# A change to a kernel

A Trainium2 kernel in raw Bass. Each change is traced through the code before it is run; then its result is given, and at the end why.

## The inputs

The reference program's inputs, by name, type and shape:

~~~text
x: float32 [1, 1024, 128]
ctx_768: float32 [1, 6404, 96]
L0_xattn_Wq: float32 [128, 128]
L0_xattn_bq: float32 [128]
L0_xattn_Wk: float32 [96, 128]
L0_xattn_bk: float32 [128]
L0_xattn_Wv: float32 [96, 128]
L0_xattn_bv: float32 [128]
L0_ffn_Wg: float32 [8, 128]
L0_ffn_ln_scale: float32 [8, 128]
L0_ffn_ln_bias: float32 [8, 128]
L0_ffn_W1: float32 [8, 128, 32]
L0_ffn_b1: float32 [8, 32]
L0_ffn_W2: float32 [8, 32, 128]
L0_ffn_b2: float32 [8, 128]
L1_xattn_Wq: float32 [128, 512]
L1_xattn_Wk: float32 [96, 512]
L1_xattn_Wv: float32 [96, 512]
L1_xattn_Wo: float32 [512, 128]
L1_xattn_bo: float32 [128]
L1_ffn_gw: float32 [128, 32]
L1_ffn_gb: float32 [32]
L1_ffn_w1: float32 [32, 128, 64]
L1_ffn_b1: float32 [32, 64]
L1_ffn_w3: float32 [32, 128, 64]
L1_ffn_b3: float32 [32, 64]
L1_ffn_w2: float32 [32, 64, 128]
L1_ffn_b2: float32 [32, 128]
L1_ffn_sw1: float32 [128, 128]
L1_ffn_sb1: float32 [128]
L1_ffn_sw3: float32 [128, 128]
L1_ffn_sb3: float32 [128]
L1_ffn_sw2: float32 [128, 128]
L1_ffn_sb2: float32 [128]
~~~

## The kernel

This version passes the check below. Parts that the changes do not touch are left out, as marked.

~~~python
from contextlib import ExitStack
import concourse.bass as bass
from concourse import mybir
F32 = mybir.dt.float32
F32R = mybir.dt.float32r
BF16 = mybir.dt.bfloat16
U32 = mybir.dt.uint32
ALU = mybir.AluOpType
ACT = mybir.ActivationFunctionType
AX = mybir.AxisListType.X
P = 128
TOK = 1024
# ... lines 13 to 16 left out
CD = 96
KT = 126
TILES = 51
# ... lines 20 to 25 left out
HEADS = 8
HD = 64
# ... lines 28 to 47 left out
FIRST_PAIRS, FIRST_KP = ((0, 1), (2, 3), (6, 7)), 4
GT = 4
GROUPS_H = -(-TILES // GT)
STEPS = TT // 2
TWO_STEPS = GROUPS_H // 2 * STEPS
FIRST_STEPS = TWO_STEPS + STEPS
KEYS_AT = (3, 6, 8, 10, 13, 15, 18, 20, 22, 24)
QUERIES_FIRST = (16, 21)
LOWEST = -3.0e38
EARLY = (3, 3, 5)
# ... lines 58 to 66 left out
RING = 16
AHEAD = RING - 1
PROBS = 2 * GT
LAST_ROWS = KEYS - (TILES - 1) * KT
def group_tiles(c):
    return min(GT, TILES - c * GT)
def rows_of(t):
    return LAST_ROWS if t == TILES - 1 else KT
def block_tiles(b):
    return range(b * GT, b * GT + group_tiles(b))
def projected_in(h, b):
    group = GROUPS_H * h + b + AHEAD
    return group if group < GROUPS_H * HEADS else None
def group_parts(g):
    n = group_tiles(g % GROUPS_H)
# ... lines 82 to 90 left out
def key_bank(g):
    return FIRST_KP + g % 2 if g < EARLY[0] else FIRST_KP
def steps_in(h, b):
    group = GROUPS_H * h + b + AHEAD - 1
    if group >= GROUPS_H * HEADS:
        return [], [], []
    steps = [group * STEPS + i for i in range(STEPS)]
    middle = [GROUPS_H * STEPS + b] if h == 0 and b < STEPS else []
# ... lines 99 to 103 left out
def by_vector(h, t):
    return h == HEADS - 1 or t % GT == GT - 1
def vector_done(h, t):
    before = h * (TILES // GT)
    return before + (max(t, 1) if h == HEADS - 1 else (t + 1) // GT)
def vector_adds(h, t):
    before = h * (TILES // GT)
    return before + (max(t, 1) if h == HEADS - 1 else t // GT + 1)
def build_program(nc, x, ctx_rows, ctx_t, a_wq, a_bq, a_wkt, a_bk, a_wv, a_bv,
# ... lines 113 to 116 left out
    with ExitStack() as ctx:
# ... lines 118 to 126 left out
        ps = ctx.enter_context(nc.psum_tensor("ps", [P, 8, HALF], F32))
# ... lines 128 to 154 left out
        wv1_f = v_mem[0:CD, 2 * TOK:2 * TOK + HEADS * HD]
# ... lines 156 to 159 left out
        in_x, in_a, in_wv, in_f0, in_c, in_f1 = (sem(f"in_{n}") for n in ("x", "a", "wv", "f0", "c", "f1"))
# ... lines 161 to 169 left out
        a_q, a_qsb, a_qhi, a_qlo, a_rows, a_chi, a_clo, a_wvs, a_qcopy, a_acczero, a_o, a_out, a_rsum, a_x = (
# ... lines 171 to 178 left out
        ring_rows = sem("ring_rows")
        c_qproj, c_qhi, c_qlo, c_qlow, c_kp, c_khi, c_kfull = (
            sem(f"c_{n}") for n in ("qproj", "qhi", "qlo", "qlow", "kp", "khi", "kfull"))
        a_ones = sem("a_ones")
        c_klo_first, c_klo = sem("c_klo_first"), sem("c_klo")
# ... lines 184 to 210 left out
        pmax, pmin, qmax, qmin, keep = (over_ctx(TT, GROUPS) for _ in range(5))
        x3_t = over_ctx(TOK)
        with ExitStack() as first:
# ... lines 214 to 223 left out
            wv1_hi = sb_a("wv1_hi", [P, HEADS * HD], F32R)
# ... lines 225 to 254 left out
        rows_hi, rows_lo = (w[0:KT, 0:CH * P].rearrange("p (j c) -> p j c", j=CH)[:, :, 0:CD + 1] for w in (wv1_hi, wv1_lo))
        with ExitStack() as second:
            def sb_b(name, shape, dt=F32):
                return second.enter_context(nc.sbuf_tensor(name, shape, dt))
            ring = sb_b("ring", [P, RING, GT, 2, KT], F32R)
# ... lines 260 to 263 left out
            chunk_max = sb_b("chunk_max", [P, 2, TT, GROUPS_H])
# ... lines 265 to 289 left out
        def f32(ap):
            return ap.bitcast(F32)
# ... lines 292 to 295 left out
        def context_lo(eng, first, end, done):
            part = slice(first, end)
            eng.wait_ge(a_chi, (end - 1) // CHUNKS + 1)
            eng.tensor_tensor(keys_hl[0:CD, part, 1, :], ctx_f.rearrange("p (n k) -> p n k", k=KT)[:, part, :],
                              f32(keys_hl[0:CD, part, 0, :]), ALU.subtract).then_inc(done, 1)
# ... lines 301 to 305 left out
        def _(sp):
# ... lines 307 to 311 left out
            for q in range(CH):
                part = slice(q * CHUNKS * KT, (q + 1) * CHUNKS * KT)
                sp.dma_start(ctx_f[:, part], ctx_t[:, part]).then_inc(in_ctx[q], 16)
                if q == 0:
                    sp.dma_start(wv1_f, c_wv_in).then_inc(in_wv, 16)
# ... lines 317 to 345 left out
            def next_weights(h):
                sp.wait_ge(c_qproj, 2 * (h - 1))
                sp.dma_start(wq1[:, h % 2, :], c_wq_in[h]).then_inc(c_wq[h % 2], 16)
                sp.wait_ge(c_kp, GROUPS_H * (h - 1))
# ... lines 350 to 383 left out
        def _(pool):
# ... lines 385 to 401 left out
            pool.wait_ge(ln_out, TT)
            context_lo(pool, 0, CLO_FIRST, a_clo)
            pool.wait_ge(a_wvs, 1)
            pool.wait_ge(a_clo, 1)
            pool.tensor_tensor(wv1_lo[0:CD, :], wv1_f, f32(wv1_hi[0:CD, :]), ALU.subtract).then_inc(a_wvs, 1)
            pool.wait_ge(a_wvs, 2)
            context_lo(pool, CLO_FIRST, CHUNKS, a_clo)
            for q in range(1, CH):
                pool.wait_ge(a_clo, q + 1)
                context_lo(pool, q * CHUNKS, (q + 1) * CHUNKS, a_clo)
            pool.wait_ge(a_clo, CH + 1)
            pool.wait_ge(a_qhi, 2)
            pool.tensor_copy(q_shift[0:CD, :], f32(q_max[0:CD, :])).then_inc(a_qcopy, 1)
            pool.wait_ge(a_qcopy, 1)
            pool.tensor_copy(q_pad[0:CD, :], f32(q_max[0:CD, :])).then_inc(a_qcopy, 1)
            pool.wait_ge(a_qcopy, 2)
            pool.wait_ge(a_qlo, 1)
            pool.tensor_tensor(q_all[0:CD, :], q_raw, f32(q_max[0:CD, :]), ALU.subtract).then_inc(a_qlo, 1)
            pool.memset(f32(keys_hl[CD:P, :, 1, :]), 0.0).then_inc(a_rows, 1)
            pool.wait_ge(a_rows, 6)
            pool.memset(f32(keys_hl[CD:CD + 1, TILES - 1, 1, PAD_AT:KT]), 1.0).then_inc(a_rows, 1)
            pool.wait_ge(a_qlo, 2)
            with pool.Fori(0, CHUNKS) as g:
                k1 = pool.snap(g + 1)
                for j in range(CH):
                    pool.wait_ge(a_rhi[j], k1)
                    pool.wait_ge(a_lo[(j - 1) % CH], k1 if j else g)
                    pool.tensor_tensor(rows_lo[:, j, :], vslot[:, j, 0:CD + 1], f32(rows_hi[:, j, :]),
                                       ALU.subtract).then_inc(a_lo[j], 1)
            pool.wait_ge(attended[CH - 1], CHUNKS)
            pool.memset(f32(q_low[0:HD, :, :]), 0.0).then_inc(ring_rows, 1)
# ... lines 433 to 439 stand in the diff
                    pool.tensor_tensor(x_tok[:, :, :], x_tok[:, :, :], bo1[:, :].unsqueeze(1).to_broadcast([P, TT, D]),
                                       ALU.add).then_inc(c_bo, 1)
                    pool.wait_ge(c_bo, 1)
                if g == AHEAD - 1:
                    pool.memset(f32(ring[0:HD, g:RING, :, 1, :]), 0.0).then_inc(ring_rows, 1)
                    pool.wait_ge(ring_rows, 2 * g + 2)
                    pool.memset(f32(ring[0:TT, g:RING, :, 1, :]), 1.0).then_inc(ring_rows, 1)
                else:
# ... lines 448 to 453 stand in the diff
                    pool.wait_ge(ln_out, 2 * TT)
                pool.tensor_tensor(ring[HD:P, g, 0:n, 1, :], k_full[:, g % 2, 0:n, :], f32(ring[HD:P, g, 0:n, 0, :]),
                                   ALU.subtract).then_inc(c_klo_first, 1)
            def normalize(h):
                pool.wait_ge(c_turn, 80 * h + 80)
                pool.wait_ge(c_acc, h + 1)
                pool.tensor_tensor(acc[:, h % BATCH, :], acc[:, h % BATCH, :], spread_sums[:, h % 2, :],
                                  ALU.mult).then_inc(c_rden, 1)
            def queries_lo(h, half):
                raw = spread_sums[half * HD:(half + 1) * HD, (h + 1) % 2, :]
                pool.wait_ge(c_kept, queries_kept(h))
                if half == 0:
                    pool.wait_ge(c_qhi, 2 * h + 2)
                    hi = q_heads[0:HD, h % 3, cols(half)]
                else:
                    pool.wait_ge(c_qlow, h + 1)
                    hi = q_low[HD:P, h % 3, cols(half)]
                pool.tensor_tensor(q_heads[HD:P, h % 3, cols(half)], raw, f32(hi), ALU.subtract).then_inc(c_qlo, 1)
            for h in range(HEADS):
                sums = psums[:, h % 2, :]
                for t in range(1, TILES):
                    if t == 4 * GT + 2 and h:
                        pool.wait_ge(c_sum, adds_to(h, t - 1))
                        normalize(h - 1)
                        pool.wait_ge(c_rden, 2 * h)
                    if t in (8 * GT, 10 * GT) and h + 2 < HEADS:
                        half = (t // GT - 8) // 2
                        pool.wait_ge(c_sum, adds_to(h, t - 1))
                        queries_lo(h + 2, half)
                        pool.wait_ge(c_qlo, 2 * (h + 2) + half + 1)
                    n, r = TILES * h + t, rows_of(t)
                    width = HALF if by_vector(h, t) else TOK
                    pool.wait_ge(c_exped, 2 * n + 2)
                    if t == 1:
                        if h >= 2:
                            pool.wait_ge(c_sums, h - 1)
                        if h == 0:
                            pool.wait_ge(c_klo_first, AHEAD)
# ... lines 492 to 498 left out
                    pool.wait_ge(c_sum, adds_to(h, TILES - 1))
                    pool.wait_ge(c_sumd, vector_done(h, TILES - 1))
                    pool.tensor_tensor(sums[:, HALF:TOK], sums[:, HALF:TOK], psums_v[:, h % 2, :], ALU.add).then_inc(c_sum, 1)
            pool.wait_ge(c_attended, TILES * HEADS)
            pool.wait_ge(c_sum, adds_to(HEADS - 1, TILES - 1))
            pool.memset(f32(spread1[2 * E1:3 * E1, :, :]), 0.0).then_inc(g_b2, 1)
            pool.wait_ge(g_b2, 2)
            pool.tensor_tensor(b2_parts[2 * E1:3 * E1, :], b2_1[:, :], f32(b2_parts[0:E1, :]), ALU.subtract).then_inc(g_b2, 1)
            pool.wait_ge(g_b2, 3)
            for m in range(PAIRS1):
                pool.wait_ge(g_whi, m + 1)
                pool.tensor_tensor(w_parts[:, m % W_SLOTS, 1, :], pair_w[:, m, 0:2 * P], f32(w_parts[:, m % W_SLOTS, 0, :]),
                                   ALU.subtract).then_inc(g_wlo, 1)
        @block.scalar
        def _(act):
            def std_of(n, twice=False):
                act.wait_ge(ln_var, n + 1)
                if twice:
                    act.activation(std[:, :], mean_var[:, :, 1], ACT.Sqrt, bias=eps2_col[:, :],
                                   scale=1.0 + EPS).then_inc(ln_std, 1)
                else:
                    act.activation(std[:, :], mean_var[:, :, 1], ACT.Sqrt, bias=eps_col[:, :]).then_inc(ln_std, 1)
            def turned(n, dst):
                act.wait_ge(tr_psum, 2 * n + 1)
                act.copy(dst[:, 0:HALF], ps[:, 6, :]).then_inc(tr_act, 1)
            act.wait_ge(consts, 4)
            act.activation(first_std[:, :], zero_col[:, :], ACT.Sqrt, bias=eps_col[:, :])
            std_of(0)
            turned(0, xn_t)
            def context_hi(q):
                part = slice(q * CHUNKS, (q + 1) * CHUNKS)
                act.wait_ge(in_ctx[q], 16)
# ... lines 531 to 541 stand in the diff
                act.wait_ge(a_vproj[j], g + 1)
                if g:
                    act.wait_ge(a_vout[j], 16 * g)
                act.copy(v_stage[:, j, :], ps[0:KT, 4 + j, :]).then_inc(a_vevac[j], 1)
                if n in (1, 5):
                    context_hi(n // 4 + 1)
            act.activation(first_std[:, :], zero_col[:, :], ACT.Exp)
            def exp0(jj, kv, kp):
                act.wait_ge(a_padd[jj], kp)
                act.wait_ge(a_plo0[jj], kp)
                for half in range(2):
                    u = 2 * jj + half
                    act.wait_ge(scored[u], kv)
                    act.activation(probs0[:, jj, cols(half)], ps[0:KT, u, :], ACT.Exp, scale=float(D) ** -0.5)
            def exp0_hi(jj, kv, kp):
                for half in range(2):
                    u = 2 * jj + half
                    act.wait_ge((a_av0, attended)[half][(jj - 1) % CH], kv if jj else kp)
                    act.activation(p_hi[:, cols(half)], ps[0:KT, u, :], ACT.Exp,
                                   scale=float(D) ** -0.5).then_inc(exped[u], 1)
            def exp_tiles(k, k1, k2):
                exp0(1, k1, k)
                exp0_hi(0, k1, k)
                exp0(2, k1, k)
                exp0_hi(1, k1, k)
                if k2 is not None:
                    exp0(0, k2, k1)
                exp0_hi(2, k1, k)
            exp0(0, 1, 0)
            with act.Fori(0, CHUNKS - 1) as g:
                exp_tiles(g, act.snap(g + 1), act.snap(g + 2))
# ... lines 573 to 583 stand in the diff
                         ps[HD:P, key_bank(g), 0:n * KT].rearrange("p (n k) -> p n k", k=KT)).then_inc(c_kfull, 1)
            act.wait_ge(in_f0, 16 * 9)
            act.copy(spread0_r[:, :, :], spread0[:, :, :]).then_inc(f_w, 1)
            for j in range(CH):
                act.wait_ge(a_vout[j], 16 * CHUNKS)
            k_first(0)
            std_of(1, twice=True)
            for g in range(1, EARLY[0]):
                k_first(g)
            turned(1, xn_t)
            for g in range(EARLY[0], EARLY[1]):
                k_first(g)
            act.wait_ge(f_biassb, 1)
            for n in range(2 * G0):
                g, half = n // 2, n % 2
                if n == 2:
                    act.wait_ge(f_pe, PE_MASK)
                    for part in range(2):
                        ins = act.copy(mask_r[:, cols(part)], ps[0:E0, B_MASK[part], :])
                    ins.then_inc(f_masktsb, 1)
                act.wait_ge(f_pe, PE_HIDDEN[n])
                act.activation(hid0[:, g, cols(half)], ps[:, B_HIDDEN[n], :], ACT.Gelu, bias=hb0[:, g:g + 1]).then_inc(f_gelu, 1)
            for g in range(EARLY[1], EARLY[2] - 1):
                k_first(g)
            std_of(2)
            k_first(EARLY[2] - 1)
            turned(2, xn_t)
            def q_hi(h, half, bank):
                act.wait_ge(c_qproj, 2 * h + half + 1)
                act.copy(q_heads[:, h % 3, cols(half)], ps[:, bank, :]).then_inc(c_qhi, 1)
            def q_rows(h):
                act.wait_ge(c_qhi, 2 * h + 2)
                act.copy(q_low[HD:P, h % 3, :], f32(q_heads[0:HD, h % 3, :])).then_inc(c_qlow, 1)
            def k_hi_parts(g, bank):
                act.wait_ge(c_kp, g + 1)
                for part, tiles in group_parts(g):
                    for half in range(2):
                        ins = act.copy(ring[half * HD:(half + 1) * HD, g % RING, tiles, 0, :],
                                       ps[part * HD:(part + 1) * HD, bank, 0:(tiles.stop - tiles.start) * KT]
                                       .rearrange("p (n k) -> p n k", k=KT))
                ins.then_inc(c_khi, 1)
            def acc_out(h):
                act.wait_ge(c_attended, TILES * (h + 1))
                if h >= BATCH:
                    act.wait_ge(c_out, 1)
                act.copy(acc[:, h % BATCH, :], ps[:, B_ACC, :]).then_inc(c_acc, 1)
            def sums_out(h):
                act.wait_ge(c_sums, h + 1)
                act.copy(spread_sums[:, h % 2, :], ps[:, B_SUMS[h], :]).then_inc(c_kept, 1)
            def queries_out(h):
                act.wait_ge(c_qproj, 2 * h + 2)
                if h >= 3:
                    act.wait_ge(c_rden, 2 * (h - 2))
                act.copy(spread_sums[:, (h + 1) % 2, :], ps[:, B_QUERIES, :]).then_inc(c_kept, 1)
            def queries_hi(h, low):
                act.wait_ge(c_kept, queries_kept(h))
                for half in range(2):
                    dst = q_low[HD:P, h % 3, cols(half)] if low else q_heads[0:HD, h % 3, cols(half)]
                    ins = act.copy(dst, spread_sums[half * HD:(half + 1) * HD, (h + 1) % 2, :])
                    if not low:
                        ins.then_inc(c_qhi, 1)
                if low:
                    ins.then_inc(c_qlow, 1)
            for half in range(2):
                q_hi(0, half, FIRST_PAIRS[2][half])
            q_rows(0)
            for n in range(FIRST_STEPS):
                if n < TWO_STEPS:
                    first = FIRST_PAIRS[2 * n % 3][0]
                    act.wait_ge(c_max, 4 * n + 2)
                    if n >= 2:
# ... lines 655 to 661 stand in the diff
            act.activation(first_std[:, :], zero_col[:, :], ACT.Exp)
            def exps(h, t):
                n, r = TILES * h + t, rows_of(t)
                if t % GT == 0:
                    h0, t0 = divmod(n + len(block_tiles(t // GT)) - 1 - PROBS, TILES)
                    if h0 < 0:
                        act.wait_ge(c_klo_first, AHEAD)
                    else:
                        act.wait_ge(c_sum, adds_to(h0, t0))
                        if vector_done(h0, t0):
                            act.wait_ge(c_sumd, vector_done(h0, t0))
                for half in range(2):
                    u = 2 * n + half
                    act.wait_ge(c_scored, u + 1)
                    act.activation(probs[0:r, n % PROBS, cols(half)], ps[0:r, score_bank(t, half), :], ACT.Exp,
                                   scale=float(HD) ** -0.5).then_inc(c_exped, 1)
            for h in range(HEADS):
                for b in range(GROUPS_H):
                    if b == 0 and h:
                        acc_out(h - 1)
                    for t in block_tiles(b):
                        exps(h, t)
                    g = projected_in(h, b)
                    if g is not None:
                        k_hi_parts(g, B_KEYS)
                    if b == 1 and h:
                        sums_out(h - 1)
                    if b == QUERIES_AT and h + 2 < HEADS:
                        queries_out(h + 2)
                    if b in (QUERIES_AT + 1, QUERIES_AT + 2) and h + 2 < HEADS:
                        queries_hi(h + 2, b == QUERIES_AT + 2)
            acc_out(HEADS - 1)
            def w_hi(m):
# ... lines 695 to 697 left out
                act.copy(w_parts[:, m % W_SLOTS, 0, :], pair_w[:, m, 0:2 * P]).then_inc(g_whi, 1)
            act.wait_ge(in_f1, 16 * 5)
            act.copy(spread1[0:2 * E1, :, :], spread_raw[0:2 * E1, :, :])
            for part in range(2):
                ins = act.copy(b2_parts[part * E1:(part + 1) * E1, :], b2_1[:, :])
# ... lines 703 to 708 left out
            act.copy(x_hi[:, 0:HALF], ps[:, B_TURN, :]).then_inc(g_xhi, 1)
            act.wait_ge(tr_psum, 8)
            act.copy(xn_t[:, HALF:TOK], ps[:, B_TURN + 1, :]).then_inc(tr_act, 1)
            act.copy(x_hi[:, HALF:TOK], ps[:, B_TURN + 1, :]).then_inc(g_xhi, 1)
# ... lines 713 to 723 left out
            def gates_out(half):
                for part in (0, 2):
                    act.copy(cw_parts[part * E1:(part + 1) * E1, cols(half)],
                             ps[0:E1, B_CHOICE + half, :]).then_inc(g_cwtsb, 1)
            for k in range(ITEMS):
                silu_of(k)
                if k < AHEAD_UP:
                    act.copy(gate_way[:, k, :], ps[:, UP_BANKS[up_set(k)][1], :]).then_inc(g_out, 1)
# ... lines 732 to 738 left out
        def _(dve):
            def layernorm(n, src, dst):
# ... lines 741 to 753 left out
                for t in range(TT):
                    dve.tensor_scalar(dst[:, t, :], src[:, t, :], mean_var[:, t, 0:1], rstd[:, t:t + 1],
                                      ALU.subtract, ALU.mult).then_inc(ln_out, 1)
# ... lines 757 to 791 left out
            def probs_lo(j, k1):
                for half in range(2):
                    dve.wait_ge(exped[2 * j + half], k1)
                    dve.tensor_tensor(p_lo[:, cols(half)], probs0[:, j, cols(half)], f32(p_hi[:, cols(half)]),
                                      ALU.subtract).then_inc((a_plo0, a_padd)[half][j], 1)
# ... lines 797 to 863 left out
            def q_lo(h, half, bank):
                dve.wait_ge(c_qhi, 2 * h + half + 1)
                q = q_heads[HD:P, h % 3, cols(half)]
                dve.tensor_tensor(q, ps[HD:P, bank, :], f32(q), ALU.subtract).then_inc(c_qlo, 1)
            def k_lo(g, bank):
                dve.wait_ge(c_khi, g + 1)
                for part, tiles in group_parts(g):
                    rows = slice(part * HD, (part + 1) * HD)
                    ins = dve.tensor_tensor(ring[HD:P, g % RING, tiles, 1, :],
                                            ps[rows, bank, 0:(tiles.stop - tiles.start) * KT]
                                            .rearrange("p (n k) -> p n k", k=KT),
                                            f32(ring[rows, g % RING, tiles, 0, :]), ALU.subtract)
                ins.then_inc(c_klo, 1)
            def maxima(step, count, banks):
                g, i = step // STEPS, 2 * (step % STEPS)
                h, c = divmod(g, GROUPS_H)
                dve.wait_ge(c_max, 2 * count + 2)
                dve.tensor_reduce(chunk_max[:, h % 2, i:i + 2, c], ps[:, banks[0]:banks[1] + 1, 0:group_tiles(c) * KT], AX,
                                  ALU.max).then_inc(c_reduced, 1)
            def row_maxima(h, count):
                dve.wait_ge(c_reduced, count)
                groups = chunk_max[:, h % 2, :, :] if h else chunk_max[:, 0, :, 0:GROUPS_H:2]
# ... lines 886 to 907 left out
                for half in range(2):
                    tiles = slice(half * (TT // 2), (half + 1) * (TT // 2))
                    ins = dve.tensor_tensor(x_tok[:, tiles, :],
                                            ps[:, PAIRS[1][half], :].rearrange("p (t d) -> p t d", d=D),
                                            x_tok[:, tiles, :], ALU.add)
                ins.then_inc(c_x, 1)
            def add_last_output():
                dve.wait_ge(c_rden, 2 * HEADS - 1)
                for t in range(TT):
                    u, half = divmod(t, 2)
                    t = half * (TT // 2) + u
                    dve.wait_ge(c_out, 3 + u // 2)
                    ins = dve.scalar_tensor_tensor(out=x_tok[:, t, :], in0=ps[:, LAST_OUT[u // 2][half], tile_cols(u)],
                                                   scalar=rden[:, t:t + 1], in1=x_tok[:, t, :], op0=ALU.mult, op1=ALU.add)
                ins.then_inc(c_x, 1)
            def first_maxima(n):
                dve.wait_ge(c_max, 4 * n + 4 if n < TWO_STEPS else 2 * (n + TWO_STEPS) + 2)
                c, i = 2 * (n // STEPS), 2 * (n % STEPS)
                if n >= TWO_STEPS:
                    first = FIRST_PAIRS[(n + TWO_STEPS) % 3][0]
                    dve.tensor_reduce(chunk_max[:, 0, i:i + 2, c], ps[:, first:first + 2, 0:group_tiles(c) * KT], AX,
                                      ALU.max).then_inc(c_reduced, 1)
                else:
                    dve.wait_ge(c_over, n + 1)
                    for half in range(2):
                        extra = beyond[:, n % 2, half, :]
                        dve.tensor_tensor_reduce(out=extra, in0=ps[:, FIRST_PAIRS[(2 * n + 1) % 3][half], 0:GT * KT], in1=extra,
                                                 scale=1.0, scalar=LOWEST, op0=ALU.add, op1=ALU.max,
                                                 accum_out=chunk_max[:, 0, i + half, c:c + 1]).then_inc(c_reduced, 1)
            for half in range(2):
                dve.wait_ge(c_qhi, half + 1)
# ... lines 939 to 946 stand in the diff
            shift(0, B_AUX)
            def add_rows(h, t):
                n, r = TILES * h + t, rows_of(t)
                first = 1 if h == HEADS - 1 else GT - 1
                sums, new = psums_v[:, h % 2, :], probs[0:KT, n % PROBS, HALF:TOK]
                dve.wait_ge(c_exped, 2 * n + 2)
                if t > first:
                    dve.wait_ge(c_sumd, vector_adds(h, t) - 1)
                    dve.tensor_tensor(sums[0:r, :], sums[0:r, :], new[0:r, :], ALU.add).then_inc(c_sumd, 1)
                    return
                if h >= 2:
                    dve.wait_ge(c_sums, h - 1)
                if h < HEADS - 1:
                    dve.tensor_copy(sums, new).then_inc(c_sumd, 1)
                else:
                    dve.tensor_tensor(sums, probs[0:KT, (n - 1) % PROBS, HALF:TOK], new, ALU.add).then_inc(c_sumd, 1)
            count = GROUPS_H * STEPS
            for h in range(HEADS):
                for b in range(GROUPS_H):
                    before, middle, behind = steps_in(h, b)
                    for k, step in enumerate(before):
                        maxima(step, count + k, PAIRS[k])
                    if h == HEADS - 1:
                        for t in block_tiles(b)[:2]:
                            if t:
                                add_rows(h, t)
                    if (h, b) == (BATCH, BATCH_AT):
                        add_outputs(0)
                    if b == GROUPS_H - 1 and h + 1 < HEADS:
                        shift(h + 1, B_SHIFT)
                    count += len(before)
# ... lines 978 to 987 left out
                    if b == GROUPS_H - 2 and h + 1 < HEADS:
# ... lines 989 to 1003 left out
            for half in range(2):
                dve.wait_ge(g_xhi, half + 1)
                dve.tensor_tensor(x_lo[:, cols(half)], ps[:, B_TURN_V + half, :], f32(x_hi[:, cols(half)]),
                                  ALU.subtract).then_inc(g_xlo, 1)
# ... lines 1008 to 1019 left out
            dve.tensor_tensor(gp, gl, over(gm, TT, E1), ALU.subtract).then_inc(g_exp, 1)
# ... lines 1021 to 1044 left out
            link(dve.tensor_tensor(gp.rearrange("p t (g m) -> p t g m", m=E1 // GROUPS), members,
                                   over(keep, TT, GROUPS, E1 // GROUPS), ALU.subtract))
# ... lines 1047 to 1069 left out
            for half in range(2):
                dve.wait_ge(g_cwtsb, 2 * half + 2)
                dve.tensor_tensor(cw_parts[E1:2 * E1, cols(half)], ps[0:E1, B_CHOICE + half, :],
                                  f32(cw_parts[0:E1, cols(half)]), ALU.subtract).then_inc(g_spread_ready, 1)
            for k in range(2, 4):
                joined(k)
            for j in range(ITEMS - 2):
                weighted(j)
                if j + 4 < AHEAD_UP:
                    joined(j + 4)
                if j + AHEAD_UP < ITEMS:
                    joined(j + AHEAD_UP)
            for half in range(2):
                dve.wait_ge(g_y, ITEMS - 1 + half)
                dve.tensor_scalar(x3_t[:, cols(half)], ps[:, B_Y + half, :], sb2[:, :], None, ALU.add).then_inc(g_fin[half], 1)
        @block.tensor
        def _(pe):
            def turn(n, src, layernorm=None):
                for t in range(TT):
                    if layernorm is not None:
                        pe.wait_ge(ln_out, layernorm * TT + t + 1)
                    ins = pe.transpose(ps[:, 6 + t // 4, tile_cols(t % 4)], src[:, t, :], ident[:, :])
                    if t % 4 == 3:
                        ins.then_inc(tr_psum, 1)
            def idle(n, bank, width=P):
                for _ in range(n):
                    pe.matmul(ps[:, bank, 0:width], ident[:, :], ident[:, 0:width], start=True, stop=True)
            def turn_idling(n, src, layernorm, bank):
                for t in range(TT):
                    pe.wait_ge(ln_out, layernorm * TT + t + 1)
                    ins = pe.transpose(ps[:, 6 + t // 4, tile_cols(t % 4)], src[:, t, :], ident[:, :])
                    if t % 4 == 3:
                        ins.then_inc(tr_psum, 1)
                    if t < TT - 1:
                        idle(1, bank, HD)
            def turned(n):
# ... lines 1106 to 1112 stand in the diff
            pe.wait_ge(in_a, 16 * 6)
            for half in range(2):
                pe.wait_ge((tr_act, tr_dve)[half], 1)
                pe.matmul(ps[:, 3 + half, :], wq0[:, :], xn_t[:, cols(half)], start=True, stop=True).then_inc(a_q, 1)
            for half in range(2):
                pe.wait_ge(a_qsb, half + 1)
                pe.matmul(ps[0:CD + 1, 6 + half, :], wkt0[:, :], q0_t[:, cols(half)], start=True, stop=True).then_inc(a_q, 1)
            def values0(n):
                g, j = divmod(n, CH)
                if n == 0:
                    pe.wait_ge(a_wvs, 2)
                if n in (0, CLO_FIRST, CHUNKS, 2 * CHUNKS):
                    pe.wait_ge(a_clo, (0, CLO_FIRST, CHUNKS, 2 * CHUNKS).index(n) + 1)
                if n == CH - 1:
                    pe.wait_ge(a_qlo, 1)
                if g:
                    pe.wait_ge(a_vevac[j], g)
                v = ps[0:KT, 4 + j, :]
                pe.matmul(v, keys_hl[0:CD, n, 0, :], wv1_hi[0:CD, :], start=True, stop=False)
                pe.matmul(v, keys_hl[0:CD, n, 0, :], wv1_lo[0:CD, :], start=False, stop=False)
                pe.matmul(v, keys_hl[0:CD, n, 1, :], wv1_hi[0:CD, :], start=False, stop=True).then_inc(a_vproj[j], 1)
            pe.wait_ge(a_ones, 2)
            pe.wait_ge(a_rows, 1)
            for g in range(CHUNKS):
                for i in range(TT):
                    if g == 0 and i % (TT // 2) == 0:
                        pe.wait_ge(a_qhi, 2 * i // TT + 1)
                    if i == 0:
                        pe.wait_ge(a_chi, (g * CH + CH - 1) // CHUNKS + 1)
                    pair = (TT * g + i) // 2
                    if i % 2 == 0 and pair >= 2:
# ... lines 1144 to 1149 stand in the diff
                values0(n)
            pe.wait_ge(c_found, 1)
            pe.wait_ge(a_vevac[0], CHUNKS)
            for t in range(TT):
                ins = pe.matmul(ps[CD:CD + 1, B_MAX + t // 4, tile_cols(t % 4)], row_max[:, t:t + 1], neg_ident[:, :],
                                start=True, stop=True)
            ins.then_inc(c_row, 1)
            values0(TILES - 1)
            def scores0(jj, kv, kp, first=False):
                pe.wait_ge(slot_keys[jj], kv)
                for half in range(2):
                    u = 2 * jj + half
                    if first:
                        pe.wait_ge(shifted, half + 1)
                    pe.wait_ge(exped[u], kp)
                    s = ps[0:KT, u, :]
                    pe.matmul(s, kslot[0:CD + 1, jj, 0, :], q_shift[0:CD + 1, cols(half)], start=True, stop=False)
                    pe.matmul(s, kslot[0:CD, jj, 0, :], q_all[0:CD, cols(half)], start=False, stop=False)
                    pe.matmul(s, kslot[0:CD + 1, jj, 1, :], q_pad[0:CD + 1, cols(half)], start=False,
                              stop=True).then_inc(scored[u], 1)
            def attend0(j, k1):
                pe.wait_ge(a_lo[j], k1)
                for half in range(2):
                    o = ps[0:CD + 1, 6 + half, :]
                    pe.wait_ge((a_plo0, a_padd)[half][j], k1)
                    pe.matmul(o, rows_hi[:, j, :], p_hi[:, cols(half)], start=False, stop=False, skip_group_check=True)
                    pe.matmul(o, rows_lo[:, j, :], p_hi[:, cols(half)], start=False, stop=False, skip_group_check=True)
                    pe.matmul(o, rows_hi[:, j, :], p_lo[:, cols(half)], start=False, stop=False,
                              skip_group_check=True).then_inc((a_av0, attended)[half][j], 1)
            pe.wait_ge(a_qlo, 2)
            def chunk0(k, k1, k2):
                scores0(2, k1, k)
                attend0(0, k1)
                if k2 is not None:
                    scores0(0, k2, k1)
                attend0(1, k1)
                if k2 is not None:
                    scores0(1, k2, k1)
                attend0(2, k1)
            scores0(0, 1, 0, first=True)
            scores0(1, 1, 0)
            pe.wait_ge(a_vevac[CH - 1], CHUNKS)
            pe.wait_ge(a_acczero, 1)
            with pe.Fori(0, CHUNKS - 1) as g:
                chunk0(g, pe.snap(g + 1), pe.snap(g + 2))
            chunk0(CHUNKS - 1, CHUNKS, None)
            pe.wait_ge(a_o, 2)
            for t in range(TT):
                ins = pe.matmul(ps[:, t % 4, (t // 4) * 256:(t // 4) * 256 + D + 1], o0[:, tile_cols(t)], wv0[:, :],
                                start=True, stop=True)
            ins.then_inc(a_out, 1)
            def k_proj(g):
                h, c = divmod(g, GROUPS_H)
                if c == 0:
# ... lines 1204 to 1210 stand in the diff
                at, width = c * GT * KT, group_tiles(c) * KT
                pe.matmul(ps[:, key_bank(g), 0:width], wk1[:, h % 2, :], ctx_f[:, at:at + width], start=True,
                          stop=True).then_inc(c_kp, 1)
            pe.wait_ge(f_w, 3)
            pe.wait_ge(consts, 1)
            for g in range(G0):
                ins = pe.matmul(ps[:, B_AUX, g:g + 1], w1b[:, tile_cols(g)], ones[:, 0:1], start=True, stop=True)
            ins.then_inc(f_pe, 1)
            for g in range(EARLY[0]):
                k_proj(g)
            pe.wait_ge(a_x, 1)
            idle(5, B_HIDDEN[2])
            turn_idling(1, xn, 1, B_HIDDEN[2])
            idle(3, B_HIDDEN[2])
            turned(1)
            pe.wait_ge(in_f0, 16 * 9)
            for t in range(TT):
                ins = pe.matmul(ps[:, B_LOGITS, t * E0:(t + 1) * E0], xn_t[:, tile_cols(t)], wgt, start=True, stop=True)
            ins.then_inc(f_pe, 1)
            def hidden(n):
                g, half = n // 2, n % 2
                pe.matmul(ps[:, B_HIDDEN[n], :], w1s[:, tile_cols(g)], xn_t[:, cols(half)], start=True, stop=True).then_inc(f_pe, 1)
            for n in range(2):
                hidden(n)
            for g in range(EARLY[0], EARLY[1]):
                k_proj(g)
            pe.wait_ge(f_step, 5)
            for t in range(TT):
                ins = pe.transpose(ps[0:E0, B_MASK[t // 4], tile_cols(t % 4)], mask0[:, t, :], ident[:, :])
            ins.then_inc(f_pe, 1)
            for n in range(2, 2 * G0):
# ... lines 1242 to 1259 left out
            for g in range(EARLY[1], EARLY[2]):
                k_proj(g)
            idle(4, B_HIDDEN[2])
            turn_idling(2, xn, 2, B_HIDDEN[2])
            idle(3, B_HIDDEN[2])
# ... lines 1265 to 1275 left out
            def k_proj_parts(g, bank):
                h, c = divmod(g, GROUPS_H)
# ... lines 1278 to 1284 left out
            def max_scores(step, banks):
                g, i = step // STEPS, 2 * (step % STEPS)
                h, c = divmod(g, GROUPS_H)
                pe.wait_ge(c_khi, g + 1)
                pe.wait_ge(c_qhi, 2 * h + 2)
                pe.wait_ge(c_qlow, h + 1)
                for half, q in enumerate((q_heads, q_low)):
                    rows = slice(half * HD, (half + 1) * HD)
                    pe.matmul(ps[:, banks[half], 0:group_tiles(c) * KT], q[rows, h % 3, tile_cols(i + half)],
                              ring[rows, g % RING, 0:group_tiles(c), 0, :], start=True, stop=True).then_inc(c_max, 1)
# ... lines 1295 to 1297 left out
            def scores1(h, t, half, reduced):
                n, r = TILES * h + t, rows_of(t)
                g, j = GROUPS_H * h + t // GT, t % GT
                if j == 0 and half == 0:
                    pe.wait_ge(c_khi, g + 1)
                    if g < AHEAD:
                        pe.wait_ge(c_klo_first, g + 1)
                    else:
                        pe.wait_ge(c_klo, g - AHEAD + 1)
# ... lines 1307 to 1315 left out
                elif n >= GT:
# ... lines 1317 to 1323 left out
                if j == 1 and half == 0 and g >= 1:
                    pe.wait_ge(c_klo, min(g, GROUPS_H * HEADS - AHEAD))
                s = ps[0:r, k % BANKS_S, :]
                pe.matmul(s, ring[:, g % RING, j, 0, 0:r], q_heads[:, h % 3, cols(half)], start=True, stop=False)
                pe.matmul(s, ring[:, g % RING, j, 1, 0:r], q_low[:, h % 3, cols(half)], start=False,
# ... lines 1329 to 1371 left out
            pe.wait_ge(ring_rows, 1)
            pe.wait_ge(c_qhi, 2)
            pe.wait_ge(c_qlow, 1)
            def first_products(c, i, banks, q_rows, start, stop):
                pe.wait_ge(c_khi, c + 1)
                for half, q in enumerate(q_rows):
                    rows = slice(half * HD, (half + 1) * HD)
                    ins = pe.matmul(ps[:, banks[half], 0:group_tiles(c) * KT], q[rows, tile_cols(i + half)],
                                    ring[rows, c % RING, 0:group_tiles(c), 0, :], start=start, stop=stop)
                    if stop:
                        ins.then_inc(c_max, 1)
            first_q = q_heads[:, 0, :], q_low[:, 0, :]
            for n in range(FIRST_STEPS):
                c, i = 2 * (n // STEPS), 2 * (n % STEPS)
                if n < TWO_STEPS:
                    banks = FIRST_PAIRS[2 * n % 3]
                    if n == 1:
                        pe.wait_ge(c_qlo, 2)
                    if n >= 2:
                        pe.wait_ge(c_reduced, 2 * n - 2)
                    first_products(c, i, banks, first_q, True, False)
                    if n < 2 * STEPS:
                        pe.wait_ge(c_neg, 1 + i // STEPS)
                    first_products(c + 1, i, banks, (q_neg, q_neg), False, True)
                    if n:
                        pe.wait_ge(c_over, n)
                    first_products(c + 1, i, FIRST_PAIRS[(2 * n + 1) % 3], first_q, True, True)
                else:
                    if n == TWO_STEPS + 1:
                        pe.wait_ge(c_over, TWO_STEPS)
                    else:
                        pe.wait_ge(c_reduced, 2 * TWO_STEPS + {0: -2, 2: 0, 3: 1}[n - TWO_STEPS])
                    first_products(c, i, FIRST_PAIRS[(n + TWO_STEPS) % 3], first_q, True, True)
                if n in KEYS_AT:
                    k_proj(EARLY[2] + KEYS_AT.index(n))
                if n in QUERIES_FIRST:
                    half = QUERIES_FIRST.index(n)
                    if half:
                        pe.wait_ge(c_qlo, 3)
                    q_proj(1, half, B_AUX)
# ... lines 1412 to 1418 stand in the diff
                    before, middle, behind = steps_in(h, b)
                    for k, step in enumerate(before):
                        pe.wait_ge(c_reduced, count + k - 1)
                        if k and h == 0 and b == 0:
                            pe.wait_ge(c_shift, 2)
                        max_scores(step, PAIRS[k])
                    reduced = count + len(before)
                    count = reduced
                    for t in block_tiles(b):
                        for half in range(2):
                            scores1(h, t, half, reduced - len(before) // 2)
                            if b == GROUPS_H - 1 and t % GT == 2 and half == 0 and h + 1 < HEADS:
                                pe.wait_ge(c_exped, 2 * (TILES * h + b * GT) + B_SHIFT + 1)
                                row_shift(h + 1, B_SHIFT)
                        if t % GT == 2:
                            if before:
                                pe.wait_ge(c_reduced, reduced)
                            for step in middle:
                                max_scores(step, PAIRS[1])
                                count += 1
                            if (h, b) == (BATCH, BATCH_AT):
                                pe.wait_ge(c_rden, 2 * BATCH)
                                for done in range(BATCH):
                                    ins = project_out(done, PAIRS[1], done == 0, done == BATCH - 1)
                                ins.then_inc(c_out, 1)
                    for k, step in enumerate(behind):
                        if k == 0:
                            pe.wait_ge(c_exped, 2 * (TILES * h + b * GT) + BANKS_S)
                        elif middle:
                            pe.wait_ge(c_reduced, count)
                        elif (h, b) == (BATCH, BATCH_AT):
# ... lines 1450 to 1472 left out
            def warm(n, bank, width=2 * D):
                for _ in range(n):
# ... lines 1475 to 1620 left out
~~~

## The check

Each version is built for the chip and then run in the instruction-level simulator with its race detector on. The run must end, and the outputs must be finite and agree with the reference within bounds. A version can fail by a data race, a semaphore race, a deadlock, NaN or inf, wrong values, a read of memory that it has not written, or a refusal by the build. The simulator fills memory that was never written with NaN and refuses most reads of bytes that still belong to an earlier tile.

## Change 1, to the kernel above

~~~diff
--- before.py
+++ after.py
@@ -433,7 +433,8 @@
             for g in range(AHEAD):
                 n = group_tiles(g % GROUPS_H)
                 if g:
-                    pool.wait_ge(c_klo_first, g)
+                    pool.wait_ge(c_klo_first, min(g, EARLY[-1]))
+                    pool.wait_ge(ring_rows, 2 * g + 1)
                 if g == EARLY[-1]:
                     pool.wait_ge(ln_out, 3 * TT)
                     pool.wait_ge(in_c, 48)
@@ -448,6 +449,8 @@
                     pool.memset(f32(ring[0:HD, g, :, 1, :]), 0.0).then_inc(ring_rows, 1)
                     pool.wait_ge(ring_rows, 2 * g + 2)
                     pool.memset(f32(ring[0:TT, g, :, 1, :]), 1.0).then_inc(ring_rows, 1)
+                if g >= EARLY[-1]:
+                    continue
                 pool.wait_ge(ring_rows, 2 * g + 3)
                 pool.wait_ge(c_kfull, g + 1)
                 if g == 1:
@@ -531,11 +534,11 @@
                 act.copy(keys_hl[0:CD, part, 0, :],
                          ctx_f.rearrange("p (n k) -> p n k", k=KT)[:, part, :]).then_inc(a_chi, 1)
             context_hi(0)
+            act.wait_ge(in_wv, 16)
+            act.copy(wv1_hi[0:CD, :], wv1_f).then_inc(a_wvs, 1)
             for half in range(2):
                 act.wait_ge(a_q, 3 + half)
                 act.copy(q_max[0:CD + 1, cols(half)], ps[0:CD + 1, 6 + half, :]).then_inc(a_qhi, 1)
-            act.wait_ge(in_wv, 16)
-            act.copy(wv1_hi[0:CD, :], wv1_f).then_inc(a_wvs, 1)
             act.copy(halves(q_raw), ps[0:CD, 6:8, :]).then_inc(a_qlo, 1)
             for n in range(TILES):
                 g, j = divmod(n, CH)
@@ -573,11 +576,13 @@
             exp_tiles(CHUNKS - 1, CHUNKS, None)
             act.wait_ge(attended[CH - 1], CHUNKS)
             act.copy(o0[:, 0:HALF], ps[0:CD + 1, 6, :]).then_inc(a_o, 1)
-            def k_first(g):
+            def k_first(g, by_vector=False):
                 n = group_tiles(g % GROUPS_H)
                 act.wait_ge(c_kp, g + 1)
                 act.copy(ring[:, g, 0:n, 0, :],
                          ps[:, key_bank(g), 0:n * KT].rearrange("p (n k) -> p n k", k=KT)).then_inc(c_khi, 1)
+                if by_vector:
+                    return
                 if g >= 2:
                     act.wait_ge(c_klo_first, g - 1)
                 act.copy(k_full[:, g % 2, 0:n, :],
@@ -655,7 +660,7 @@
                         act.wait_ge(c_reduced, 2 * n - 2)
                     act.activation(beyond[:, n % 2], ps[:, first:first + 2, 0:GT * KT], ACT.Relu).then_inc(c_over, 1)
                 if n in KEYS_AT:
-                    k_first(EARLY[2] + KEYS_AT.index(n))
+                    k_first(EARLY[2] + KEYS_AT.index(n), by_vector=True)
                 if n in QUERIES_FIRST:
                     q_hi(1, QUERIES_FIRST.index(n), B_AUX)
             q_rows(1)
@@ -939,8 +944,15 @@
                 dve.tensor_scalar(q_neg[:, cols(half)], ps[:, FIRST_PAIRS[2][half], :], -1.0, None, ALU.mult).then_inc(c_neg, 1)
             for half in range(2):
                 q_lo(0, half, FIRST_PAIRS[2][half])
+            def k_lo_early(g):
+                n = group_tiles(g % GROUPS_H)
+                dve.wait_ge(c_khi, g + 1)
+                dve.tensor_tensor(ring[HD:P, g, 0:n, 1, :], ps[HD:P, key_bank(g), 0:n * KT].rearrange("p (n k) -> p n k", k=KT),
+                                  f32(ring[HD:P, g, 0:n, 0, :]), ALU.subtract).then_inc(c_klo_first, 1)
             for n in range(FIRST_STEPS):
                 first_maxima(n)
+                if n in KEYS_AT:
+                    k_lo_early(EARLY[2] + KEYS_AT.index(n))
                 if n in QUERIES_FIRST:
                     q_lo(1, QUERIES_FIRST.index(n), B_AUX)
             row_maxima(0, GROUPS_H * STEPS)
@@ -1106,7 +1118,7 @@
                 pe.wait_ge(tr_act, n + 1)
                 pe.wait_ge(tr_dve, n + 1)
             pe.wait_ge(consts, 1)
-            for _ in range(30):
+            for _ in range(19):
                 pe.matmul(ps[:, 5, 0:P], ones[:, :], ones[:, :], start=True, stop=True)
             pe.wait_ge(in_id, 16)
             turn_idling(0, xn, 0, 5)
@@ -1144,6 +1156,8 @@
                         pe.wait_ge(max_reduced, pair - 1)
                     pe.matmul(ps[:, i % 4, 0:CK], q_max[0:CD + 1, tile_cols(i)],
                               keys_hl[0:CD + 1, g * CH:g * CH + CH, 0, :], start=True, stop=True).then_inc(max_scored, 1)
+                    if g == 0 and i in (1, 3, 5):
+                        idle(3, 5)
                     if g and i in (1, 3, 5):
                         values0((g - 1) * CH + i // 2)
             for n in (TILES - 3, TILES - 2):
@@ -1204,7 +1218,9 @@
                     pe.wait_ge(c_wk[h % 2], 16 * (h // 2 + 1))
                 if g == 1:
                     pe.wait_ge(f_biassb, 1)
-                if g >= 1 and key_bank(g) == key_bank(g - 1):
+                if g > EARLY[-1]:
+                    pe.wait_ge(c_klo_first, g)
+                elif g >= 1 and key_bank(g) == key_bank(g - 1):
                     pe.wait_ge(c_kfull, g)
                 elif g >= 2:
                     pe.wait_ge(c_kfull, g - 1)
@@ -1412,7 +1428,7 @@
             pe.wait_ge(c_qlo, 4)
             pe.wait_ge(ring_rows, 2 * AHEAD + 1)
             row_shift(0, B_AUX)
-            pe.wait_ge(c_kfull, AHEAD)
+            pe.wait_ge(c_klo_first, AHEAD)
             count = GROUPS_H * STEPS
             for h in range(HEADS):
                 for b in range(GROUPS_H):
~~~

### Trace

1. Hunks in order.
- Pool group loop: the wait on `c_klo_first` is capped at `min(g, EARLY[-1])`, and a wait `ring_rows` 2g+1 is added.
- Pool: `continue` for g >= 5 drops the `c_kfull` wait and the subtraction into `ring[HD:P, g, 0:n, 1, :]`.
- ACT: the `in_wv` wait and the `wv1_hi` copy move ahead of the two `a_q` waits.
- ACT `k_first`: with `by_vector` it returns before the `k_full` copy and the `c_kfull` increment.
- ACT step loop: groups from `KEYS_AT` pass `by_vector=True`.
- DVE: `k_lo_early` is added. It reads `key_bank(g)` and ring plane 0, writes ring plane 1, and increments `c_klo_first`.
- PE: the warm-up goes from 30 to 19 matmuls in bank 5.
- PE: `idle(3, 5)` is added at g == 0, i in (1, 3, 5), bank 5.
- PE `k_proj`: g > 5 waits `c_klo_first` g.
- PE: before the head loop, `c_klo_first` AHEAD replaces `c_kfull` AHEAD.

2. Constants. TILES 51 and GT 4 give GROUPS_H 13. TT is TOK/P = 8 (turn places 4 transposes in each of 2 banks), so STEPS 4, TWO_STEPS 24, FIRST_STEPS 28. AHEAD is 15. `KEYS_AT` has ten entries, so groups 5 to 14 go to the Vector engine and groups 0 to 4 stay on Pool. 5 + 10 = 15 agrees with AHEAD.

3. `ring_rows`. The `q_low` memset gives 1, and each g adds 2. At g = 1 the new wait is 3, which is 1 + 2. At g = 6 it is 13 = 1 + 12. At g = 14 it is 29; then the wait for 30 and the last memset give 31 = 2*AHEAD+1, PE's value. Pool alone increments and waits before each next increment. The `continue` skips the 2g+3 wait, but the next trip's 2(g+1)+1 is the same number. Closed.

4. Moved `wv1_hi` copy. Its input is `wv1_f`, guarded by `in_wv` 16, whose DMA sits right after the first context part on SP. `a_wvs` becomes 1 from ACT; Pool waits 1, then makes it 2. Nothing before `a_wvs` 1 in the printed Pool block depends on the later `a_qhi` copies: `context_lo` needs `a_chi`, which `context_hi(0)` supplies before the moved lines. No cycle is visible.

5. Warm-up and idle matmuls. Bank 5 is `4 + j` for j = 1, first used by `values0(1)`. At g == 0 no `values0` runs, since `if g and i in (1, 3, 5)` needs g. Score matmuls use banks `i % 4`, the query projection used 3 and 4, and ACT reads 6 and 7 there. PE writes land in issue order according to the Trainium skill's page on PSUM, and the later `start=True` in `values0` replaces the idle values. `ident` was read by the transposes already. Closed.

6. `k_lo_early` operands. Output is `ring[HD:P, g, 0:n, 1, :]`, inputs are `ps[HD:P, 4, 0:n*KT]` and `ring[HD:P, g, 0:n, 0, :]`. All start at partition 64, and one input is in PSUM, which is legal for the Vector engine. Shapes are 64 x n x 126; for g = 12, n = 3, matching `group_tiles`. Plane 0 and the bank are both covered by `c_khi` g+1, incremented by the ACT copy that reads the bank, so ACT and DVE do not overlap in bank 4. Pool's memset touches partitions 0 to 63 only.

7. Does bank 4 get overwritten too early? g = 5: `5 > 5` is false, `key_bank(5) == key_bank(4)`, so the wait is `c_kfull` 5, from `k_first(4)`, the last reader of that bank for group 4. g = 6 waits `c_klo_first` 6. g = 14 waits 14. DVE's increment for g is behind `c_khi` g+1, so its group 6 increment cannot come before `k_proj(6)`. Value 6 thus needs Pool's five and DVE's first. This wait is unambiguous, as are 7 to 15.

8. Deadlock. `k_proj(5)` is at n = 3, `k_proj(6)` at n = 6. DVE does `k_lo_early(5)` after `first_maxima(3)`, which needs `c_max` 16, issued by PE in n = 3 before `k_proj(5)`. PE at n = 6 already waits `c_reduced` 10, that is, both halves of n = 4. Last: `k_proj(14)` at n = 24, `first_maxima(24)` waits 98 = 96 + 2. No cycle.

9. `c_klo_first` has now two incrementing engines: Pool for g = 0 to 4, DVE for g = 5 to 14. Is DVE's first increment ordered after Pool's last ones? Pool's own waits are `pool.wait_ge(c_klo_first, min(g, EARLY[-1]))`: 4 at g = 4, 5 at g = 5 and later.
The chain to DVE's increment is: `dve.wait_ge(c_khi, 6)`, from ACT `k_first(5)`, after `act.wait_ge(c_kp, 6)`, from PE `k_proj(5)`, after `c_kfull` 5, from ACT `k_first(4)`. That one waits `act.wait_ge(c_klo_first, g - 1)` with g = 4, so 3. The chain holds only Pool's groups 0, 1 and 2.

10. Can another printed path carry Pool's groups 3 and 4 to DVE? PE waits `ring_rows` 1 only, met before the Pool loop, plus `c_khi`, `c_kfull`, `c_qhi`, `c_qlow`, `c_qlo`, `c_neg`, `c_over` and `c_reduced`, all fed by ACT and DVE here. `first_maxima` waits `c_max` and `c_over`. `q_hi`, `q_rows` and `q_lo` take nothing from Pool. Some PE and DVE lines between are left out, but no printed line orders it.

11. Consequence with values. Let Pool have completed groups 0 to 3, value 4, with the group 4 subtraction in flight. DVE finishes group 5: the value is 5. Pool's wait for 5 at g = 5, meant for its own group 4, passes on DVE's increment. On another schedule it passes on Pool's own. With Pool delayed further, value 3 plus DVE's one also meets the wait for 4. Thus different increments can meet one wait.

12. Does it damage data? At g = 5 Pool goes on to slot 5 and `x_tok`, not slot 4, and PE reads plane 1 only after 15. No printed line misuses slot 4, so the fault lies in the semaphore rather than in the values. By the usual pace Pool may well be ahead of DVE's n = 3, but no semaphore says so.

13. `c_klo_first` AHEAD before the head loop needs all fifteen, so bank 4 is free and every low plane is written. ACT's and Pool's later waits for 15 are equally safe.

14. Weighing: data hazards, operand rules and counts close. What remains is step 9's pair of unordered increments from two engines on `c_klo_first`, beneath Pool's waits for 4 and 5. A detector that works by ordering rather than by lucky timing should report it; the left-out lines are the main doubt. The forecast is a semaphore race.

Verdict before the run: it fails with a semaphore race (chance of passing: 17 in 100).

### Result

The version failed with a semaphore race.

~~~text
SemaphoreRace: DVE (I-5139) increments semaphore 192:c_klo_first from 5 to 6 and is not ordered after Pool (I-369)'s wait for it >= 4, which can be met by Pool (I-367) (incremented it to 4) and also by this update: on hardware the wait may pass after either.
~~~

## Trying a fix

Step 9 found this fault. DVE's increment of `c_klo_first` from 5 to 6 is `k_lo_early(5)`; Pool's wait for 4 opens its group 4. The repair must order DVE's increments after Pool's five; waiting inside `k_lo_early` also covers the wait for 5.

~~~diff
--- before.py
+++ after.py
@@ -946,4 +946,5 @@
                 q_lo(0, half, FIRST_PAIRS[2][half])
             def k_lo_early(g):
+                dve.wait_ge(c_klo_first, g)
                 n = group_tiles(g % GROUPS_H)
                 dve.wait_ge(c_khi, g + 1)
~~~

For group 5 DVE now waits for 5, which only Pool's increments can supply, so every DVE increment follows those that Pool's waits count. Later calls wait for a value that `k_proj` already required. Pool's group 4 needs `k_first(4)` and no later DVE work, so no deadlock is visible. The main remaining risk is a hidden fault: Pool's memsets for later slots now run ahead, possibly over memory that left-out lines still use. Chance of passing: 84 in 100.

The patched version passed the check.

The run confirms that one added wait cures the fault for the check; the patched version was not run on a chip. "Must order DVE's increments after Pool's five" is too strong: ordering after Pool's waits for 4 and 5 would also serve. DVE's group 5 gives up any overlap with Pool's group 4; later calls add nothing that `k_proj` did not already require. No hunk was tested alone.

## Why change 1 failed

An increment that a `wait_ge` did not count is safe when it is ordered after that wait, or after the increments that the wait counted. The message names the first order; the passing patch supplies the second. Before change 1 the printed lines gave this semaphore one incrementing engine, Pool.

By the printed lines what follows an early pass of Pool's wait touches other bytes: Pool goes on to another ring slot and `x_tok`, and `k_proj(6)` needs Pool's five plus DVE's one.

On a chip. The checker objects to this; whether harm to the result on a chip follows is not settled here (not run).

The trace in hindsight. The trace's forecast was right, and for the reported cause; step 9 decided it. One phrase is false. Step 3: "waits before each next increment"; between the `q_low` memset and group 0's first memset there is no `ring_rows` wait, since both waits at the loop's head stand under `if g:`. The values up to 31 hold. Step 10 left a doubt about omitted lines; the message settles that none orders the pair. Step 12's guess that Pool is ahead agrees with the move from 5 to 6. The patched version's pass shows no second fault behind this one.

To carry over. When part of a counted loop moves to a second engine that increments the same semaphore, trace the new engine's first increment back and check, for each `wait_ge` on any engine that does not count it, that it is ordered after that wait or after the increments which that wait counts, even if the final count is right.
